# A change to a kernel

A Trainium2 kernel in Tile for eight cores. Each change is traced through the code before it is run; then its result is given, and at the end why.

## The inputs

From the reference program:

~~~python
kernel_name = 'mk_conv_seq_d2_conv_nchw384_r4_2826e3'
~~~

The reference program's inputs, by name, type and shape, before any split over the cores:

~~~text
x: bfloat16 [16, 96, 56, 56]
L0_conv_dw_w: bfloat16 [96, 1, 7, 7]
L0_conv_dw_b: bfloat16 [96]
L0_conv_ln_w: bfloat16 [96]
L0_conv_ln_b: bfloat16 [96]
L0_conv_w1: bfloat16 [96, 384]
L0_conv_b1: bfloat16 [384]
L0_conv_grn_gamma: bfloat16 [384]
L0_conv_grn_beta: bfloat16 [384]
L0_conv_w2: bfloat16 [384, 96]
L0_conv_b2: bfloat16 [96]
L1_conv_weight: bfloat16 [96, 1, 3, 3]
L1_conv_bias: bfloat16 [96]
~~~

## The kernel

This version passes the check below.

~~~python
import ml_dtypes
import numpy as np
from concourse import bass, mybir
from concourse.libnrt import PhysicalAddress, get_dma_mask_from_physical, logical_to_physical_core_id
BF = mybir.dt.bfloat16
F32 = mybir.dt.float32
I32 = mybir.dt.int32
AF = mybir.ActivationFunctionType
ALU = mybir.AluOpType
ET = mybir.EngineType
AX = mybir.AxisListType
HW = 3136
IMG = 96 * HW
Q = 65536.0
HALF = 0.5 - 2.0 ** -7
SETS = ((0, 9), (36, 5))
def input_shard_spec():
    return {"x": (("core_a", "core_b", "hbm"), None, None, None)}
def _consts():
    p = np.arange(128)
    k = p // 16 % 4
    m16 = p[:, None] % 16 == np.arange(16)[None]
    m32 = p[:, None] % 32 == np.arange(32)[None]
    ones8 = p[:, None] // 16 == np.arange(8)[None]
    ident = np.eye(128)
    one = np.ones((128, 96))
    dym = np.stack([(2 * k[:, None] + e - par) == np.arange(7)[None] for e in range(2) for par in range(2)], 1).reshape(128, 28)
    edge = np.stack([k >= 2, k >= 1, k >= 1, k <= 2, k <= 2, k <= 1], 1)
    return np.concatenate([a.astype(np.float32) for a in (m16, m32, ones8, ident, one, dym, edge)], axis=1).astype(ml_dtypes.bfloat16)
def rsqrt(nc, pool, v, shape, iters, name):
    P, W = shape
    y = pool.tile([P, W], F32, name=name + "_y", tag=f"ry{W}", bufs=2)
    t = pool.tile([P, W], F32, name=name + "_t", tag=f"rt{W}", bufs=2)
    nc.vector.tensor_scalar(out=t[:].bitcast(I32), in0=v.bitcast(I32), scalar1=1, scalar2=None, op0=ALU.logical_shift_right)
    nc.vector.tensor_scalar(out=y[:].bitcast(I32), in0=t[:].bitcast(I32), scalar1=-1.0, scalar2=float(0x5F3759DF), op0=ALU.mult, op1=ALU.add)
    for _ in range(iters):
        nc.vector.tensor_tensor(out=t[:], in0=y[:], in1=y[:], op=ALU.mult)
        nc.vector.scalar_tensor_tensor(out=t[:], in0=t[:], scalar=-0.5, in1=v, op0=ALU.mult, op1=ALU.mult)
        nc.vector.scalar_tensor_tensor(out=y[:], in0=t[:], scalar=1.5, in1=y[:], op0=ALU.add, op1=ALU.mult)
    return y
def kernel(tc, ins, outs):
    nc = tc.nc
    x, out = ins["x"], outs[0]
    G = [list(range(8))]
    def dap(name, off, dims):
        h = ins[name]
        return bass.AP(h.tensor if hasattr(h, "tensor") else h, off, dims)
    with tc.sbuf_pool(name="w", bufs=1) as wp, tc.sbuf_pool(name="d", bufs=1) as dp, \
            tc.psum_pool(name="ps", bufs=4) as pp, tc.psum_pool(name="ph", bufs=2) as ph, \
            tc.manual_schedule(engines={ET.PE, ET.Activation, ET.DVE, ET.SP}):
        rcv = [[[wp.tile([128, 8, 56 * r], BF, name=f"rcv{i}{h}{b}") for b in range(3)] for h, (_, r) in enumerate(SETS)] for i in range(2)]
        allrcv = [t[:] for i in rcv for h in i for t in h]
        def pbank(name):
            return pp.tile([128, 512], F32, name=name, tag="w")
        def pbank2(name):
            return ph.tile([128, 2, 512], F32, name=name, tag="h")
        C = _consts()
        cst = wp.tile([128, C.shape[1]], BF, name="cst")
        cdr = nc.inline_tensor(C)
        off = [0]
        def cut(n):
            off[0] += n
            return cst[:, off[0] - n:off[0]]
        m16, m32, ones8, ident, onesb, dym, edge = cut(16), cut(32), cut(8), cut(128), cut(96), cut(28), cut(6)
        XT = {}
        def mask(t, r0, r1, m):
            nc.gpsimd.tensor_tensor(out=t[:, r0:r1, :], in0=t[:, r0:r1, :], in1=m.unsqueeze(2).to_broadcast([128, r1 - r0, 56]), op=ALU.mult)
        def load_x(img, B, engs):
            t = dp.tile([128, 56, 56], BF, name=f"x_{img}_{B}", tag="x", bufs=6)
            XT[img, B] = t
            f = t[:].rearrange("p r w -> p (r w)")
            for bb in range(2):
                eng = engs[bb]
                base = img * IMG + (32 * B + 16 * bb) * HW
                lo, hi, q = 0, 56, 64 * bb
                first, last = (img, B, bb) == (0, 0, 0), (img, B, bb) == (1, 2, 1)
                if first:
                    lo = 3
                    nc.gpsimd.memset(t[0:64, 0:3, :], 0.0)
                if last:
                    hi = 53
                    nc.gpsimd.memset(t[64:128, 53:56, :], 0.0)
                eng.dma_start(out=f[q:q + 64, 56 * lo:56 * hi], in_=dap("x", base + 56 * (lo - 3), [[112, 4], [HW, 16], [1, 56 * (hi - lo)]]))
                if first:
                    eng.dma_start(out=f[32:64, 0:168], in_=dap("x", base + 56, [[112, 2], [HW, 16], [1, 168]]))
                    eng.dma_start(out=f[16:32, 56:168], in_=dap("x", base, [[HW, 16], [1, 112]]))
                if last:
                    eng.dma_start(out=f[64:96, 53 * 56:], in_=dap("x", base + 50 * 56, [[112, 2], [HW, 16], [1, 168]]))
                    eng.dma_start(out=f[96:112, 53 * 56:55 * 56], in_=dap("x", base + 54 * 56, [[HW, 16], [1, 112]]))
            mask(t, 0, 3, edge[:, 0:3])
            mask(t, 53, 56, edge[:, 3:6])
        def small(name, shape, dims, eng):
            t = wp.tile(shape, BF, name=name + "_s")
            eng.dma_start(out=t[:], in_=dap(name, 0, dims))
            return t
        def col(name, eng):
            return small(name, [96, 1], [[1, 96], [1, 1]], eng)
        def hid(name, eng):
            return small(name, [128, 3], [[1, 128], [128, 3]], eng)
        def f32(t, shape, name):
            f = wp.tile(shape, F32, name=name + "_f")
            nc.vector.tensor_copy(f[:], t[:])
            return f
        dwn = small("L0_conv_dw_w", [96, 7, 7], [[49, 96], [1, 49]], nc.sync)
        nc.scalar.dma_start(out=cst[:], in_=cdr[:, :])
        load_x(1, 0, (nc.sync, nc.scalar))
        dwbn = col("L0_conv_dw_b", nc.scalar)
        lnwn = col("L0_conv_ln_w", nc.scalar)
        w1n = small("L0_conv_w1", [96, 384], [[384, 96], [1, 384]], nc.scalar)
        load_x(1, 1, (nc.sync, nc.sync))
        load_x(1, 2, (nc.sync, nc.sync))
        cbn = col("L1_conv_bias", nc.scalar)
        lnb = col("L0_conv_ln_b", nc.scalar)
        b1n = hid("L0_conv_b1", nc.scalar)
        load_x(0, 0, (nc.sync, nc.sync))
        gamn = hid("L0_conv_grn_gamma", nc.sync)
        bet = hid("L0_conv_grn_beta", nc.sync)
        b2n = col("L0_conv_b2", nc.sync)
        cwn = small("L1_conv_weight", [96, 9], [[9, 96], [1, 9]], nc.sync)
        w2n = small("L0_conv_w2", [128, 3, 96], [[96, 128], [96 * 128, 3], [1, 96]], nc.sync)
        load_x(0, 1, (nc.sync, nc.sync))
        load_x(0, 2, (nc.sync, nc.sync))
        Xs = {}
        def load_xn(img):
            t = dp.tile([128, 56, 56], BF, name=f"xn{img}", tag="x", bufs=6)
            Xs[img] = t
            nc.sync.dma_start(out=t[0:96], in_=x[img])
            nc.gpsimd.tensor_scalar(out=t[0:96], in0=t[0:96], scalar1=Q, scalar2=None, op0=ALU.mult)
        pid = nc.sync.partition_id()
        is0 = pid == 0
        sel16 = wp.tile([96, 6, 8, 16], BF, name="sel16")
        nc.vector.tensor_copy(sel16[:], ident[0:96, 0:96].rearrange("p (b c) -> p b c", b=6).unsqueeze(2).to_broadcast([96, 6, 8, 16]))
        sel32 = wp.tile([96, 3, 4, 32], BF, name="sel32")
        def sel(t, b):
            return t[:, b].rearrange("p n k -> p (n k)")
        Wc = wp.tile([128, 3, 7, 2, 2, 16], BF, name="Wc")
        wps = pbank2("wps")
        dwf = dwn[:].rearrange("p a b -> p (a b)")
        for B in range(3):
            for bb in range(2):
                nc.tensor.matmul(wps[64 * bb:64 * bb + 64, 0, 49 * B:49 * B + 49], lhsT=sel16[:, 2 * B + bb, 0:4].rearrange("p n k -> p (n k)"), rhs=dwf, start=True, stop=True, tile_position=(0, 64 * bb))
        wv = wps[:, 0, 0:147].rearrange("p (b y x) -> p b x y", b=3, y=7)
        def dw_weights(B):
            pr = dp.tile([128, 4, 7, 7], F32, name=f"pr{B}", tag="pr", bufs=1)
            ws = dp.tile([128, 4, 7], F32, name=f"ws{B}", tag="ws", bufs=1)
            nc.vector.tensor_tensor(out=pr[:], in0=wv[:, B].unsqueeze(1).to_broadcast([128, 4, 7, 7]), in1=dym.rearrange("p (q y) -> p q y", q=4).unsqueeze(2).to_broadcast([128, 4, 7, 7]), op=ALU.mult)
            nc.vector.tensor_reduce(out=ws[:], in_=pr[:], axis=AX.X, op=ALU.add)
            nc.vector.tensor_tensor(
                out=Wc[:, B].rearrange("p x e a c -> p x (e a) c"),
                in0=ws[:].rearrange("p q x -> p x q").unsqueeze(3).to_broadcast([128, 7, 4, 16]),
                in1=m16.unsqueeze(1).unsqueeze(1).to_broadcast([128, 7, 4, 16]), op=ALU.mult)
        dw_weights(0)
        vps = pbank("vps")
        for b in range(6):
            nc.tensor.matmul(vps[:, b:b + 1], lhsT=sel(sel16, b), rhs=dwbn[:], start=True, stop=True)
        db8 = wp.tile([128, 6], F32, name="db8")
        nc.vector.tensor_copy(db8[:], vps[:, 0:6])
        dw_weights(1)
        dw_weights(2)
        W1q = wp.tile([128, 3, 384], BF, name="W1q")
        b1p = wp.tile([128, 3], F32, name="b1p")
        P = {}
        def setup_w1():
            lnw = f32(lnwn, [96, 1], "lnw")
            w1s = dp.tile([96, 384], F32, name="w1s", tag="sq", bufs=1)
            nc.vector.tensor_scalar(out=w1s[:], in0=w1n[:], scalar1=lnw[:, 0:1], scalar2=None, op0=ALU.mult)
            w1sb = dp.tile([96, 384], BF, name="w1sb", tag="w1c", bufs=2)
            nc.vector.tensor_copy(w1sb[:], w1s[:])
            nc.vector.tensor_copy(sel32[:], ident[0:96, 0:96].rearrange("p (b c) -> p b c", b=3).unsqueeze(2).to_broadcast([96, 3, 4, 32]))
            yield
            cs = pbank("cs")
            nc.tensor.matmul(cs[0:96, 0:384], lhsT=onesb[0:96, 0:96], rhs=w1sb[:], start=True, stop=True)
            w1c = dp.tile([96, 384], BF, name="w1c", tag="w1c", bufs=2)
            nc.vector.scalar_tensor_tensor(out=w1c[:], in0=cs[0:96, 0:384], scalar=-1.0 / 96, in1=w1s[:], op0=ALU.mult, op1=ALU.add)
            yield
            for b in range(3):
                q = pbank(f"w1q{b}")
                nc.tensor.matmul(q[:, 0:384], lhsT=sel(sel32, b), rhs=w1c[:], start=True, stop=True)
                nc.scalar.copy(W1q[:, b, :], q[:, 0:384])
            yield
        def setup_rest():
            q = pbank("q1")
            for h in range(3):
                nc.tensor.matmul(q[:, h:h + 1], lhsT=w1n[:, 128 * h:128 * h + 128], rhs=lnb[:], start=True, stop=True)
            for b in range(3):
                nc.tensor.matmul(q[:, 3 + b:4 + b], lhsT=sel(sel32, b), rhs=cbn[:], start=True, stop=True)
            for h in range(3):
                nc.tensor.matmul(q[0:96, 6:7], lhsT=w2n[:, h, :], rhs=bet[:, h:h + 1], start=h == 0, stop=h == 2)
            b1 = f32(b1n, [128, 3], "b1")
            gam = f32(gamn, [128, 3], "gam")
            b2 = f32(b2n, [96, 1], "b2")
            cw = f32(cwn, [96, 9], "cw")
            nc.vector.tensor_tensor(out=b1p[:], in0=q[:, 0:3], in1=b1[:], op=ALU.add)
            b2p = wp.tile([96, 1], F32, name="b2p")
            nc.vector.tensor_tensor(out=b2p[:], in0=q[0:96, 6:7], in1=b2[:], op=ALU.add)
            nc.vector.tensor_scalar(out=b2p[:], in0=b2p[:], scalar1=Q, scalar2=-HALF, op0=ALU.mult, op1=ALU.add)
            bi = wp.tile([128, 3], F32, name="bi")
            nc.vector.tensor_scalar(out=bi[:], in0=q[:, 3:6], scalar1=Q, scalar2=-HALF, op0=ALU.mult, op1=ALU.add)
            bq = wp.tile([128, 3], F32, name="bq")
            bqi = wp.tile([128, 3], I32, name="bqi")
            nc.vector.tensor_copy(bqi[:], bi[:])
            nc.vector.tensor_scalar(out=bq[:], in0=bqi[:], scalar1=1.0 / Q, scalar2=32767.0, op0=ALU.mult, op1=ALU.min)
            ab, pw, gg, sg = (wp.tile([96, 9], F32, name=n) for n in ("ab", "pw", "gg", "sg"))
            nc.vector.tensor_scalar(out=ab[:].bitcast(I32), in0=cw[:].bitcast(I32), scalar1=0x7FFFFFFF, scalar2=None, op0=ALU.bitwise_and)
            nc.vector.tensor_scalar(out=sg[:], in0=cw[:], scalar1=0.0, scalar2=None, op0=ALU.is_lt)
            nc.vector.tensor_scalar(out=ab[:], in0=ab[:], scalar1=2.0 ** -14, scalar2=1.0, op0=ALU.max, op1=ALU.min)
            nc.vector.scalar_tensor_tensor(out=sg[:], in0=cw[:], scalar=0.0, in1=sg[:], op0=ALU.is_gt, op1=ALU.subtract)
            nc.vector.tensor_scalar(out=pw[:].bitcast(I32), in0=ab[:].bitcast(I32), scalar1=0x7F800000, scalar2=None, op0=ALU.bitwise_and)
            nc.vector.scalar_tensor_tensor(out=gg[:], in0=pw[:], scalar=2.0 ** 0.5, in1=ab[:], op0=ALU.mult, op1=ALU.is_lt)
            nc.vector.scalar_tensor_tensor(out=pw[:], in0=gg[:], scalar=1.0, in1=pw[:], op0=ALU.add, op1=ALU.mult)
            nc.vector.tensor_tensor(out=pw[:], in0=pw[:], in1=sg[:], op=ALU.mult)
            W2d = wp.tile([96, 9, 32], BF, name="W2d")
            nc.vector.tensor_tensor(out=W2d[:], in0=pw[:].unsqueeze(2).to_broadcast([96, 9, 32]), in1=m32[0:96].unsqueeze(1).to_broadcast([96, 9, 32]), op=ALU.mult)
            P.update(gam=gam, b2p=b2p, bq=bq, W2d=W2d)
            yield
        onesf = wp.tile([128, 128], F32, name="onesf")
        nc.gpsimd.memset(onesf[:], 1.0)
        Z = wp.tile([96, 58, 56], BF, name="Z")
        nc.gpsimd.memset(Z[:, 0:1, :], 0.0)
        nc.gpsimd.memset(Z[:, 57:58, :], 0.0)
        S = []
        st = {}
        def conv1(img, wide):
            y = dp.tile([128, 6, 392], BF, name=f"y{img}", tag="y", bufs=2)
            D = dp.tile([128, 3, 2, 392], BF, name=f"D{img}", tag="D", bufs=2)
            if not S:
                S.append(pbank("S"))
            Sx = S[0][:, 128 * img:128 * img + 128]
            y2s = {}
            def stats(u):
                for q in range(2):
                    for t in range(4):
                        src = (y[:, u] if q == 0 else y2s[u][:])[:, 98 * t:98 * t + 98]
                        nc.tensor.matmul(Sx[0:98, 64 * q + 8 * t:64 * q + 8 * t + 8], lhsT=src, rhs=ones8, start=(u, t, q) == (0, 0, 0), stop=(u, t, q) == (5, 3, 1))
            steps = [(e, dx) for e in range(2) for dx in (3, 0, 1, 2, 4, 5, 6)]
            for B in range(3):
                if B < wide:
                    pt = pbank2(f"c1_{img}_{B}")
                    ps = [pt[:, bb] for bb in range(2)]
                else:
                    ps = [pbank(f"c1_{img}_{B}_{bb}")[:] for bb in range(2)]
                for n, (e, dx) in enumerate(steps):
                    w0, w1_ = max(0, 3 - dx), min(56, 59 - dx)
                    for j in range(4):
                        for bb in range(2):
                            P0 = 64 * bb
                            o = ps[bb][32 * j:32 * j + 32, 0:392].rearrange("p (i w) -> p i w", w=56)[:, :, w0:w1_]
                            w = Wc[P0:P0 + 64, B, dx, e].rearrange("p a c -> p (a c)")
                            r = XT[img, B][P0:P0 + 64, 14 * j + e:14 * j + 14:2, w0 + dx - 3:w1_ + dx - 3]
                            nc.tensor.matmul(o, lhsT=w, rhs=r, start=n == 0, stop=n == 13, tile_position=(P0, 32 * j))
                    if n == 6:
                        if B:
                            stats(2 * B - 2)
                            stats(2 * B - 1)
                        yield
                for bb in range(2):
                    u = 2 * B + bb
                    nc.scalar.activation(y[:, u, :], ps[bb][:, 0:392], AF.Identity, bias=db8[:, u:u + 1])
                    y2s[u] = dp.tile([128, 392], BF, name=f"y2_{img}_{u}", tag="y2", bufs=2)
                    nc.vector.tensor_tensor(out=y2s[u][:], in0=y[:, u, :], in1=y[:, u, :], op=ALU.mult)
                nc.vector.tensor_copy(D[:, B], y[:, 2 * B:2 * B + 2, :])
                if B == 2:
                    for j in range(4):
                        lo, hi = 32 * j, 32 * j + 16
                        nc.sync.dma_start(out=D[hi:hi + 16, :, 0, :], in_=y[lo:hi, 1:6:2, :])
                        nc.sync.dma_start(out=D[lo:hi, :, 1, :], in_=y[hi:hi + 16, 0:6:2, :])
                yield
            stats(4)
            stats(5)
            mu2 = dp.tile([98, 32], F32, name=f"mu2{img}", tag="mu2", bufs=2)
            var = dp.tile([98, 32], F32, name=f"var{img}", tag="var", bufs=2)
            nc.scalar.activation(mu2[:], Sx[0:98, 0:32], AF.Square, scale=1.0 / 96)
            nc.vector.scalar_tensor_tensor(out=var[:], in0=Sx[0:98, 64:96], scalar=1.0 / 96, in1=mu2[:], op0=ALU.mult, op1=ALU.subtract)
            nc.vector.tensor_scalar(out=var[:], in0=var[:], scalar1=0.0, scalar2=1e-6, op0=ALU.max, op1=ALU.add)
            rs = rsqrt(nc, dp, var[:], (98, 32), 2, f"ln{img}")
            rx = [dp.tile([98, 4, 4, 32], BF, name=f"rx{img}{a}", tag="rx", bufs=2) for a in range(2)]
            rv = rs[:].rearrange("p (t j a) -> p a t j", t=4, a=2)
            for a in range(2):
                nc.vector.tensor_copy(rx[a][:], rv[:, a].unsqueeze(3).to_broadcast([98, 4, 4, 32]))
            yield
            R = pbank2(f"R{img}")
            for a in range(2):
                for t in range(4):
                    nc.tensor.matmul(R[:, a, 98 * t:98 * t + 98], lhsT=rx[a][:, t].rearrange("p j c -> p (j c)"), rhs=ident[0:98, 0:98], start=True, stop=True)
                Rb = dp.tile([128, 392], BF, name=f"Rb{img}{a}", tag="Rb", bufs=2)
                nc.scalar.copy(Rb[:], R[:, a, 0:392])
                for B in range(3):
                    nc.vector.tensor_tensor(out=D[:, B, a], in0=D[:, B, a], in1=Rb[:], op=ALU.mult)
            st[img, "D"] = D
            yield
        def pw1(img):
            D = st[img, "D"]
            g = dp.tile([128, 3, 4, 2, 392], BF, name=f"g{img}", tag="g", bufs=2)
            st[img, "g"] = g
            ss = dp.tile([128, 3, 4], F32, name=f"ss{img}", tag="ss", bufs=2)
            for h in range(3):
                for a in range(2):
                    tl = [pbank2(f"h{img}_{h}_{a}_{k}") for k in range(2)]
                    for B in range(3):
                        for j in range(4):
                            nc.tensor.matmul(tl[j // 2][:, j % 2, 0:392], lhsT=W1q[32 * j:32 * j + 32, B, 128 * h:128 * h + 128], rhs=D[32 * j:32 * j + 32, B, a, :], start=B == 0, stop=B == 2, tile_position=(32 * j, 0))
                    for k in range(2):
                        nc.scalar.activation(g[:, h, 2 * k:2 * k + 2, a, :], tl[k][:, :, 0:392], AF.Gelu, bias=b1p[:, h:h + 1])
                    for k in range(2):
                        go = g[:, h, 2 * k:2 * k + 2, a, :]
                        acc = ss[:, h, 2 * a + k:2 * a + k + 1]
                        act = k == 1 and a == 1
                        sq = dp.tile([128, 2, 392], BF, name=f"sq{img}_{h}_{a}_{k}", tag="sqa" if act else "sq", bufs=1)
                        if act:
                            nc.scalar.activation(sq[:], go, AF.Square, accum_out=acc)
                        else:
                            nc.vector.scalar_tensor_tensor(out=sq[:], in0=go, scalar=1.0, in1=go, op0=ALU.mult, op1=ALU.mult, accum_out=acc)
                    yield
            s1 = dp.tile([128, 3], F32, name=f"s1{img}", tag="s1", bufs=2)
            nc.vector.tensor_reduce(out=s1[:], in_=ss[:], axis=AX.X, op=ALU.add)
            rr = rsqrt(nc, dp, s1[:], (128, 3), 2, f"gr{img}")
            gx = dp.tile([128, 3], F32, name=f"gx{img}", tag="gx", bufs=2)
            nc.vector.tensor_tensor(out=gx[:], in0=s1[:], in1=rr[:], op=ALU.mult)
            yield
            tot = pbank(f"tot{img}")
            for h in range(3):
                nc.tensor.matmul(tot[:, 0:1], lhsT=onesf[:], rhs=gx[:, h:h + 1], start=h == 0, stop=h == 2)
            den = dp.tile([128, 1], F32, name=f"den{img}", tag="den", bufs=2)
            nc.vector.tensor_scalar(out=den[:], in0=tot[:, 0:1], scalar1=1.0 / 384, scalar2=1e-6, op0=ALU.mult, op1=ALU.add)
            nc.vector.reciprocal(den[:], den[:])
            sc = dp.tile([128, 3], F32, name=f"sc{img}", tag="sc", bufs=2)
            nc.vector.scalar_tensor_tensor(out=sc[:], in0=gx[:], scalar=den[:, 0:1], in1=P["gam"][:], op0=ALU.mult, op1=ALU.mult)
            nc.vector.tensor_scalar(out=sc[:], in0=sc[:], scalar1=1.0, scalar2=Q, op0=ALU.add, op1=ALU.mult)
            w2s = dp.tile([128, 3, 96], BF, name=f"w2s{img}", tag="w2s", bufs=2)
            for h in range(3):
                nc.vector.tensor_scalar(out=w2s[:, h, :], in0=w2n[:, h, :], scalar1=sc[:, h:h + 1], scalar2=None, op0=ALU.mult)
            st[img, "w2s"] = w2s
            yield
        def back(img, cc, onact):
            g, w2s = st[img, "g"], st[img, "w2s"]
            def zc(j, par):
                act = (j, par) in onact
                zp = pbank(f"z{img}_{j}_{par}")
                r0, r1 = 14 * j + par, 14 * j + 14
                xs = Xs[img][0:96, r0:r1:2, :]
                zv = zp[0:96, 0:392].rearrange("p (i w) -> p i w", w=56)
                for h in range(3):
                    nc.tensor.matmul(zp[0:96, 0:392], lhsT=w2s[:, h, :], rhs=g[:, h, j, par, :], start=h == 0, stop=h == 2 and not act)
                if act:
                    nc.tensor.matmul(zv, lhsT=ident[0:96, 0:96], rhs=xs, start=False, stop=True)
                t = dp.tile([96, 7, 56], I32, name=f"t{img}_{j}_{par}", tag="t", bufs=2)
                if act:
                    nc.scalar.activation(t[:], zv, AF.Identity, bias=P["b2p"][:, 0:1])
                else:
                    nc.vector.scalar_tensor_tensor(out=t[:], in0=zv, scalar=P["b2p"][:, 0:1], in1=xs, op0=ALU.add, op1=ALU.add)
                nc.vector.tensor_scalar(out=Z[:, 1 + r0:1 + r1:2, :], in0=t[:], scalar1=1.0 / Q, scalar2=32767.0, op0=ALU.mult, op1=ALU.min)
            taps = [(1, 1)] + [(dy, dx) for dy in range(3) for dx in range(3) if (dy, dx) != (1, 1)]
            def c2(hf):
                base, R = SETS[hf]
                c = [pbank(f"c2_{img}_{hf}_{b}") for b in range(3)]
                for n, (dy, dx) in enumerate(taps):
                    w0, w1_ = max(0, 1 - dx), min(56, 57 - dx)
                    for j in range(4):
                        for b in range(3):
                            o = c[b][32 * j:32 * j + 32, 0:56 * R].rearrange("p (i w) -> p i w", w=56)[:, :, w0:w1_]
                            r0 = base + R * j + dy
                            nc.tensor.matmul(o, lhsT=P["W2d"][32 * b:32 * b + 32, 3 * dy + dx, :], rhs=Z[32 * b:32 * b + 32, r0:r0 + R, w0 + dx - 1:w1_ + dx - 1], start=n == 0, stop=n == 8, tile_position=(32 * b, 32 * j))
                    if n == 4:
                        yield
                for b in range(3):
                    nc.scalar.activation(rcv[img][hf][b][:, 0, :], c[b][:, 0:56 * R], AF.Identity, bias=P["bq"][:, b:b + 1])
                for b in range(3):
                    send(cc, img, hf, b)
                yield
            for k in range(6):
                zc(k // 2, k % 2)
                yield
            yield from c2(0)
            for k in range(6, 8):
                zc(k // 2, k % 2)
                yield
            yield from c2(1)
        def send(cc, img, hf, b):
            base, R = SETS[hf]
            buf = rcv[img][hf][b]
            sem = cc.sems[6 * img + 3 * hf + b]
            for arm in tc.SwitchCoreId([ET.Pool], n=256):
                me = arm.logical % 8
                def phys(r):
                    return logical_to_physical_core_id(arm.logical - me + r, arm.node_id_4, trn_type="TRN2")
                dst, src = phys(0), int(arm) % 128
                pa = PhysicalAddress.from_phys(dst, node_id=arm.node_id_4)
                if me != 0:
                    cc.remote_dma(buf[:, me], buf[:, 0], remote_sem=sem, pid=pa.pnc, routing_id=pa.rid, dma_engine_mask=get_dma_mask_from_physical(src, dst))
                else:
                    if (img, hf, b) == (1, 0, 0):
                        cc.wait_entry_barrier(synchronizes=allrcv)
                    tot = sum(bin(get_dma_mask_from_physical(phys(r), dst)).count("1") for r in range(1, 8))
                    cc.wait_inc(sem, tot, acquire=[buf[:]])
            od = out.rearrange("(r i) (b c) h w -> i b c r (h w)", i=2, b=3)[img, b]
            for j in range(4):
                r0 = 56 * (base + R * j)
                nc.sync.dma_start(out=od[:, :, r0:r0 + 56 * R], in_=buf[32 * j:32 * j + 32], cond=is0)
        def run(*gens):
            for q in gens:
                for _ in q:
                    pass
        def take(q, n=1):
            for _ in range(n):
                next(q)
        with tc.collective(replica_groups=G, shared_outs=allrcv, sems=12) as cc:
            cA, cB, pA, pB = conv1(1, 3), conv1(0, 1), pw1(1), pw1(0)
            sw = setup_w1()
            load_xn(1)
            load_xn(0)
            take(sw)
            take(cA, 2)
            take(sw)
            take(cA)
            take(sw)
            take(cA)
            run(setup_rest())
            take(cA, 2)
            take(cB)
            take(cA)
            take(cB, 2)
            take(cA)
            run(cA)
            take(cB)
            take(pA)
            take(cB)
            take(pA)
            take(cB)
            take(pA)
            take(cB)
            take(pA, 2)
            take(cB)
            run(cB)
            take(pA, 2)
            take(pB)
            take(pA)
            run(pA)
            bA, bB = back(1, cc, ()), None
            take(pB)
            take(bA, 2)
            take(pB)
            take(bA, 4)
            take(pB)
            take(bA, 2)
            take(pB)
            take(bA, 2)
            take(pB)
            take(pB)
            take(bA, 2)
            run(bA)
            run(pB)
            run(back(0, cc, ((0, 0), (1, 0), (2, 0), (3, 0))))
~~~

## The check

Each version is built for the chip and then run in the instruction-level simulator with its race detector on. The run must end, and the outputs must be finite and agree with the reference within bounds. A version can fail by a data race, a semaphore race, a deadlock, NaN or inf, wrong values, a read of memory that it has not written, or a refusal by the build. The simulator fills memory that was never written with NaN and refuses most reads of bytes that still belong to an earlier tile. Tile gives a tile its slot at its first write; tiles of one tag take their slots in the order in which the code first writes them, while other ready work may be reordered; a deadlock over slots is found when the kernel is built.

## Change 1, to the kernel above

~~~diff
--- before.py
+++ after.py
@@ -21,7 +21,7 @@
     k = p // 16 % 4
     m16 = p[:, None] % 16 == np.arange(16)[None]
     m32 = p[:, None] % 32 == np.arange(32)[None]
-    ones8 = p[:, None] // 16 == np.arange(8)[None]
+    ones8 = p[:, None] // 32 * 2 + p[:, None] % 2 == np.arange(8)[None]
     ident = np.eye(128)
     one = np.ones((128, 96))
     dym = np.stack([(2 * k[:, None] + e - par) == np.arange(7)[None] for e in range(2) for par in range(2)], 1).reshape(128, 28)
@@ -125,48 +125,44 @@
             t = dp.tile([128, 56, 56], BF, name=f"xn{img}", tag="x", bufs=6)
             Xs[img] = t
             nc.sync.dma_start(out=t[0:96], in_=x[img])
-            nc.gpsimd.tensor_scalar(out=t[0:96], in0=t[0:96], scalar1=Q, scalar2=None, op0=ALU.mult)
         pid = nc.sync.partition_id()
         is0 = pid == 0
-        sel16 = wp.tile([96, 6, 8, 16], BF, name="sel16")
-        nc.vector.tensor_copy(sel16[:], ident[0:96, 0:96].rearrange("p (b c) -> p b c", b=6).unsqueeze(2).to_broadcast([96, 6, 8, 16]))
-        sel32 = wp.tile([96, 3, 4, 32], BF, name="sel32")
-        def sel(t, b):
-            return t[:, b].rearrange("p n k -> p (n k)")
-        Wc = wp.tile([128, 3, 7, 2, 2, 16], BF, name="Wc")
+        def rep(cols, dims):
+            return cols.to_broadcast(dims)
+        Wc = wp.tile([128, 3, 7, 2, 16, 2], BF, name="Wc")
         wps = pbank2("wps")
         dwf = dwn[:].rearrange("p a b -> p (a b)")
         for B in range(3):
             for bb in range(2):
-                nc.tensor.matmul(wps[64 * bb:64 * bb + 64, 0, 49 * B:49 * B + 49], lhsT=sel16[:, 2 * B + bb, 0:4].rearrange("p n k -> p (n k)"), rhs=dwf, start=True, stop=True, tile_position=(0, 64 * bb))
+                nc.tensor.matmul(wps[64 * bb:64 * bb + 64, 0, 49 * B:49 * B + 49], lhsT=rep(ident[0:96, 32 * B + 16 * bb:32 * B + 16 * bb + 16].unsqueeze(1), [96, 4, 16]), rhs=dwf, start=True, stop=True, tile_position=(0, 64 * bb))
         wv = wps[:, 0, 0:147].rearrange("p (b y x) -> p b x y", b=3, y=7)
         def dw_weights(B):
             pr = dp.tile([128, 4, 7, 7], F32, name=f"pr{B}", tag="pr", bufs=1)
-            ws = dp.tile([128, 4, 7], F32, name=f"ws{B}", tag="ws", bufs=1)
+            ws = dp.tile([128, 7, 4], F32, name=f"ws{B}", tag="ws", bufs=1)
             nc.vector.tensor_tensor(out=pr[:], in0=wv[:, B].unsqueeze(1).to_broadcast([128, 4, 7, 7]), in1=dym.rearrange("p (q y) -> p q y", q=4).unsqueeze(2).to_broadcast([128, 4, 7, 7]), op=ALU.mult)
-            nc.vector.tensor_reduce(out=ws[:], in_=pr[:], axis=AX.X, op=ALU.add)
+            nc.vector.tensor_reduce(out=ws[:].rearrange("p x q -> p q x"), in_=pr[:], axis=AX.X, op=ALU.add)
             nc.vector.tensor_tensor(
-                out=Wc[:, B].rearrange("p x e a c -> p x (e a) c"),
-                in0=ws[:].rearrange("p q x -> p x q").unsqueeze(3).to_broadcast([128, 7, 4, 16]),
-                in1=m16.unsqueeze(1).unsqueeze(1).to_broadcast([128, 7, 4, 16]), op=ALU.mult)
+                out=Wc[:, B].rearrange("p x e c a -> p (x e) c a"),
+                in0=ws[:].rearrange("p x q -> p (x q)").rearrange("p (x a) -> p x a", a=2).unsqueeze(2).to_broadcast([128, 14, 16, 2]),
+                in1=m16.unsqueeze(1).unsqueeze(3).to_broadcast([128, 14, 16, 2]), op=ALU.mult)
         dw_weights(0)
-        vps = pbank("vps")
-        for b in range(6):
-            nc.tensor.matmul(vps[:, b:b + 1], lhsT=sel(sel16, b), rhs=dwbn[:], start=True, stop=True)
-        db8 = wp.tile([128, 6], F32, name="db8")
-        nc.vector.tensor_copy(db8[:], vps[:, 0:6])
         dw_weights(1)
         dw_weights(2)
+        db8 = wp.tile([128, 6], F32, name="db8")
+        def setup_db():
+            vps = pbank("vps")
+            for b in range(6):
+                nc.tensor.matmul(vps[:, b:b + 1], lhsT=rep(ident[0:96, 16 * b:16 * b + 16].unsqueeze(1).unsqueeze(3), [96, 4, 16, 2]), rhs=dwbn[:], start=True, stop=True)
+            nc.vector.tensor_copy(db8[:], vps[:, 0:6])
         W1q = wp.tile([128, 3, 384], BF, name="W1q")
         b1p = wp.tile([128, 3], F32, name="b1p")
         P = {}
         def setup_w1():
             lnw = f32(lnwn, [96, 1], "lnw")
-            w1s = dp.tile([96, 384], F32, name="w1s", tag="sq", bufs=1)
+            w1s = dp.tile([96, 384], F32, name="w1s", tag="sq", bufs=2)
             nc.vector.tensor_scalar(out=w1s[:], in0=w1n[:], scalar1=lnw[:, 0:1], scalar2=None, op0=ALU.mult)
             w1sb = dp.tile([96, 384], BF, name="w1sb", tag="w1c", bufs=2)
             nc.vector.tensor_copy(w1sb[:], w1s[:])
-            nc.vector.tensor_copy(sel32[:], ident[0:96, 0:96].rearrange("p (b c) -> p b c", b=3).unsqueeze(2).to_broadcast([96, 3, 4, 32]))
             yield
             cs = pbank("cs")
             nc.tensor.matmul(cs[0:96, 0:384], lhsT=onesb[0:96, 0:96], rhs=w1sb[:], start=True, stop=True)
@@ -175,15 +171,17 @@
             yield
             for b in range(3):
                 q = pbank(f"w1q{b}")
-                nc.tensor.matmul(q[:, 0:384], lhsT=sel(sel32, b), rhs=w1c[:], start=True, stop=True)
+                nc.tensor.matmul(q[:, 0:384], lhsT=rep(ident[0:96, 32 * b:32 * b + 32].rearrange("p (q c) -> p c q", q=2).unsqueeze(1), [96, 4, 16, 2]), rhs=w1c[:], start=True, stop=True)
                 nc.scalar.copy(W1q[:, b, :], q[:, 0:384])
             yield
+        half = wp.tile([128, 1], F32, name="half")
+        nc.gpsimd.memset(half[:], 0.5)
         def setup_rest():
             q = pbank("q1")
             for h in range(3):
                 nc.tensor.matmul(q[:, h:h + 1], lhsT=w1n[:, 128 * h:128 * h + 128], rhs=lnb[:], start=True, stop=True)
             for b in range(3):
-                nc.tensor.matmul(q[:, 3 + b:4 + b], lhsT=sel(sel32, b), rhs=cbn[:], start=True, stop=True)
+                nc.tensor.matmul(q[:, 3 + b:4 + b], lhsT=rep(ident[0:96, 32 * b:32 * b + 32].unsqueeze(1), [96, 4, 32]), rhs=cbn[:], start=True, stop=True)
             for h in range(3):
                 nc.tensor.matmul(q[0:96, 6:7], lhsT=w2n[:, h, :], rhs=bet[:, h:h + 1], start=h == 0, stop=h == 2)
             b1 = f32(b1n, [128, 3], "b1")
@@ -193,25 +191,30 @@
             nc.vector.tensor_tensor(out=b1p[:], in0=q[:, 0:3], in1=b1[:], op=ALU.add)
             b2p = wp.tile([96, 1], F32, name="b2p")
             nc.vector.tensor_tensor(out=b2p[:], in0=q[0:96, 6:7], in1=b2[:], op=ALU.add)
-            nc.vector.tensor_scalar(out=b2p[:], in0=b2p[:], scalar1=Q, scalar2=-HALF, op0=ALU.mult, op1=ALU.add)
             bi = wp.tile([128, 3], F32, name="bi")
             nc.vector.tensor_scalar(out=bi[:], in0=q[:, 3:6], scalar1=Q, scalar2=-HALF, op0=ALU.mult, op1=ALU.add)
-            bq = wp.tile([128, 3], F32, name="bq")
-            bqi = wp.tile([128, 3], I32, name="bqi")
-            nc.vector.tensor_copy(bqi[:], bi[:])
-            nc.vector.tensor_scalar(out=bq[:], in0=bqi[:], scalar1=1.0 / Q, scalar2=32767.0, op0=ALU.mult, op1=ALU.min)
+            nc.vector.tensor_scalar(out=b2p[:], in0=b2p[:], scalar1=Q, scalar2=-HALF, op0=ALU.mult, op1=ALU.add)
             ab, pw, gg, sg = (wp.tile([96, 9], F32, name=n) for n in ("ab", "pw", "gg", "sg"))
             nc.vector.tensor_scalar(out=ab[:].bitcast(I32), in0=cw[:].bitcast(I32), scalar1=0x7FFFFFFF, scalar2=None, op0=ALU.bitwise_and)
             nc.vector.tensor_scalar(out=sg[:], in0=cw[:], scalar1=0.0, scalar2=None, op0=ALU.is_lt)
             nc.vector.tensor_scalar(out=ab[:], in0=ab[:], scalar1=2.0 ** -14, scalar2=1.0, op0=ALU.max, op1=ALU.min)
             nc.vector.scalar_tensor_tensor(out=sg[:], in0=cw[:], scalar=0.0, in1=sg[:], op0=ALU.is_gt, op1=ALU.subtract)
+            bq = wp.tile([128, 3], F32, name="bq")
+            bqi = wp.tile([128, 3], I32, name="bqi")
+            nc.vector.tensor_copy(bqi[:], bi[:])
             nc.vector.tensor_scalar(out=pw[:].bitcast(I32), in0=ab[:].bitcast(I32), scalar1=0x7F800000, scalar2=None, op0=ALU.bitwise_and)
+            nc.vector.tensor_scalar(out=bq[:], in0=bqi[:], scalar1=1.0 / Q, scalar2=32767.0, op0=ALU.mult, op1=ALU.min)
             nc.vector.scalar_tensor_tensor(out=gg[:], in0=pw[:], scalar=2.0 ** 0.5, in1=ab[:], op0=ALU.mult, op1=ALU.is_lt)
             nc.vector.scalar_tensor_tensor(out=pw[:], in0=gg[:], scalar=1.0, in1=pw[:], op0=ALU.add, op1=ALU.mult)
-            nc.vector.tensor_tensor(out=pw[:], in0=pw[:], in1=sg[:], op=ALU.mult)
+            nc.vector.scalar_tensor_tensor(out=pw[:], in0=pw[:], scalar=1.0 / Q, in1=sg[:], op0=ALU.mult, op1=ALU.mult)
             W2d = wp.tile([96, 9, 32], BF, name="W2d")
             nc.vector.tensor_tensor(out=W2d[:], in0=pw[:].unsqueeze(2).to_broadcast([96, 9, 32]), in1=m32[0:96].unsqueeze(1).to_broadcast([96, 9, 32]), op=ALU.mult)
-            P.update(gam=gam, b2p=b2p, bq=bq, W2d=W2d)
+            w2q = wp.tile([128, 3, 96], F32, name="w2q")
+            nc.vector.tensor_scalar(out=w2q[:], in0=w2n[:], scalar1=Q, scalar2=None, op0=ALU.mult)
+            w2g = wp.tile([128, 3, 96], F32, name="w2g")
+            for h in range(3):
+                nc.vector.tensor_scalar(out=w2g[:, h, :], in0=w2q[:, h, :], scalar1=gam[:, h:h + 1], scalar2=None, op0=ALU.mult)
+            P.update(b2p=b2p, bq=bq, W2d=W2d, w2q=w2q, w2g=w2g)
             yield
         onesf = wp.tile([128, 128], F32, name="onesf")
         nc.gpsimd.memset(onesf[:], 1.0)
@@ -220,7 +223,7 @@
         nc.gpsimd.memset(Z[:, 57:58, :], 0.0)
         S = []
         st = {}
-        def conv1(img, wide):
+        def conv1(img, wide, lead):
             y = dp.tile([128, 6, 392], BF, name=f"y{img}", tag="y", bufs=2)
             D = dp.tile([128, 3, 2, 392], BF, name=f"D{img}", tag="D", bufs=2)
             if not S:
@@ -245,54 +248,73 @@
                         for bb in range(2):
                             P0 = 64 * bb
                             o = ps[bb][32 * j:32 * j + 32, 0:392].rearrange("p (i w) -> p i w", w=56)[:, :, w0:w1_]
-                            w = Wc[P0:P0 + 64, B, dx, e].rearrange("p a c -> p (a c)")
+                            w = Wc[P0:P0 + 64, B, dx, e].rearrange("p c a -> p (c a)")
                             r = XT[img, B][P0:P0 + 64, 14 * j + e:14 * j + 14:2, w0 + dx - 3:w1_ + dx - 3]
                             nc.tensor.matmul(o, lhsT=w, rhs=r, start=n == 0, stop=n == 13, tile_position=(P0, 32 * j))
+                    if n == 3:
+                        yield
                     if n == 6:
                         if B:
                             stats(2 * B - 2)
+                        yield
+                    if n == 10:
+                        if B:
                             stats(2 * B - 1)
                         yield
                 for bb in range(2):
                     u = 2 * B + bb
                     nc.scalar.activation(y[:, u, :], ps[bb][:, 0:392], AF.Identity, bias=db8[:, u:u + 1])
+                eng = nc.vector if lead or B == 2 else nc.gpsimd
+                for bb in range(2):
+                    u = 2 * B + bb
                     y2s[u] = dp.tile([128, 392], BF, name=f"y2_{img}_{u}", tag="y2", bufs=2)
-                    nc.vector.tensor_tensor(out=y2s[u][:], in0=y[:, u, :], in1=y[:, u, :], op=ALU.mult)
-                nc.vector.tensor_copy(D[:, B], y[:, 2 * B:2 * B + 2, :])
-                if B == 2:
-                    for j in range(4):
-                        lo, hi = 32 * j, 32 * j + 16
-                        nc.sync.dma_start(out=D[hi:hi + 16, :, 0, :], in_=y[lo:hi, 1:6:2, :])
-                        nc.sync.dma_start(out=D[lo:hi, :, 1, :], in_=y[hi:hi + 16, 0:6:2, :])
+                    eng.tensor_tensor(out=y2s[u][:], in0=y[:, u, :], in1=y[:, u, :], op=ALU.mult)
+                eng.tensor_copy(D[:, B], y[:, 2 * B:2 * B + 2, :])
+                nc.sync.dma_start(out=D[1:128:2, B, 0, :], in_=y[0:128:2, 2 * B + 1, :])
+                nc.sync.dma_start(out=D[0:128:2, B, 1, :], in_=y[1:128:2, 2 * B, :])
                 yield
             stats(4)
             stats(5)
+            yield
             mu2 = dp.tile([98, 32], F32, name=f"mu2{img}", tag="mu2", bufs=2)
             var = dp.tile([98, 32], F32, name=f"var{img}", tag="var", bufs=2)
             nc.scalar.activation(mu2[:], Sx[0:98, 0:32], AF.Square, scale=1.0 / 96)
             nc.vector.scalar_tensor_tensor(out=var[:], in0=Sx[0:98, 64:96], scalar=1.0 / 96, in1=mu2[:], op0=ALU.mult, op1=ALU.subtract)
             nc.vector.tensor_scalar(out=var[:], in0=var[:], scalar1=0.0, scalar2=1e-6, op0=ALU.max, op1=ALU.add)
-            rs = rsqrt(nc, dp, var[:], (98, 32), 2, f"ln{img}")
-            rx = [dp.tile([98, 4, 4, 32], BF, name=f"rx{img}{a}", tag="rx", bufs=2) for a in range(2)]
+            rs = dp.tile([98, 32], BF, name=f"rs{img}", tag="rs", bufs=2)
+            if lead:
+                nc.scalar.activation(mu2[:], var[:], AF.Sqrt)
+                with nc.allow_low_precision("bf16 scale"):
+                    nc.vector.reciprocal(rs[:], mu2[:])
+            else:
+                nc.vector.tensor_copy(rs[:], rsqrt(nc, dp, var[:], (98, 32), 2, f"ln{img}")[:])
+            yield
             rv = rs[:].rearrange("p (t j a) -> p a t j", t=4, a=2)
-            for a in range(2):
-                nc.vector.tensor_copy(rx[a][:], rv[:, a].unsqueeze(3).to_broadcast([98, 4, 4, 32]))
-            yield
-            R = pbank2(f"R{img}")
+            if lead:
+                Rt = pbank2(f"R{img}")
+                R = [Rt[:, a] for a in range(2)]
+            else:
+                R = [pbank(f"R{img}{a}")[:] for a in range(2)]
+            Rb = [dp.tile([128, 392], BF, name=f"Rb{img}{a}", tag="Rb", bufs=2) for a in range(2)]
             for a in range(2):
                 for t in range(4):
-                    nc.tensor.matmul(R[:, a, 98 * t:98 * t + 98], lhsT=rx[a][:, t].rearrange("p j c -> p (j c)"), rhs=ident[0:98, 0:98], start=True, stop=True)
-                Rb = dp.tile([128, 392], BF, name=f"Rb{img}{a}", tag="Rb", bufs=2)
-                nc.scalar.copy(Rb[:], R[:, a, 0:392])
+                    nc.tensor.matmul(R[a][:, 98 * t:98 * t + 98], lhsT=rep(rv[:, a, t].unsqueeze(2), [98, 4, 32]), rhs=ident[0:98, 0:98], start=True, stop=True)
+                nc.scalar.copy(Rb[a][:], R[a][:, 0:392])
+            yield
+            for a in range(2):
                 for B in range(3):
-                    nc.vector.tensor_tensor(out=D[:, B, a], in0=D[:, B, a], in1=Rb[:], op=ALU.mult)
+                    nc.vector.tensor_tensor(out=D[:, B, a], in0=D[:, B, a], in1=Rb[a][:], op=ALU.mult)
             st[img, "D"] = D
             yield
-        def pw1(img):
+        def pw1(img, pool_sq):
             D = st[img, "D"]
             g = dp.tile([128, 3, 4, 2, 392], BF, name=f"g{img}", tag="g", bufs=2)
             st[img, "g"] = g
-            ss = dp.tile([128, 3, 4], F32, name=f"ss{img}", tag="ss", bufs=2)
+            ss = dp.tile([128, 3, 5], F32, name=f"ss{img}", tag="ss", bufs=2)
+            s1 = dp.tile([128, 3], F32, name=f"s1{img}", tag="s1", bufs=2)
+            gx = dp.tile([128, 3], F32, name=f"gx{img}", tag="gx", bufs=2)
+            wg = dp.tile([128, 3, 96], F32, name=f"wg{img}", tag="wg", bufs=1)
+            late = []
             for h in range(3):
                 for a in range(2):
                     tl = [pbank2(f"h{img}_{h}_{a}_{k}") for k in range(2)]
@@ -302,36 +324,44 @@
                     for k in range(2):
                         nc.scalar.activation(g[:, h, 2 * k:2 * k + 2, a, :], tl[k][:, :, 0:392], AF.Gelu, bias=b1p[:, h:h + 1])
                     for k in range(2):
-                        go = g[:, h, 2 * k:2 * k + 2, a, :]
-                        acc = ss[:, h, 2 * a + k:2 * a + k + 1]
-                        act = k == 1 and a == 1
-                        sq = dp.tile([128, 2, 392], BF, name=f"sq{img}_{h}_{a}_{k}", tag="sqa" if act else "sq", bufs=1)
-                        if act:
-                            nc.scalar.activation(sq[:], go, AF.Square, accum_out=acc)
+                        c = 2 * a + k
+                        if (h, c) == (2, 3):
+                            sa, sd = (dp.tile([128, 392], BF, name=f"sq{img}{q}", tag="sqh", bufs=2) for q in "ad")
+                            nc.scalar.activation(sa[:], g[:, h, 3, a, :], AF.Square, accum_out=ss[:, h, 4:5])
+                            sq2(g[:, h, 2, a, :], ss[:, h, 3:4], sd, False)
                         else:
-                            nc.vector.scalar_tensor_tensor(out=sq[:], in0=go, scalar=1.0, in1=go, op0=ALU.mult, op1=ALU.mult, accum_out=acc)
+                            go = g[:, h, 2 * k:2 * k + 2, a, :]
+                            o = dp.tile([128, 2, 392], BF, name=f"sq{img}_{h}_{c}", tag="sq", bufs=2)
+                            f = sq2(go, ss[:, h, c:c + 1], o, (h, c) in pool_sq)
+                            if f:
+                                late.append(f)
+                    if a == 1:
+                        for f in late:
+                            f()
+                        late = []
+                        nc.vector.tensor_reduce(out=s1[:, h:h + 1], in_=ss[:, h, 0:5 if h == 2 else 4], axis=AX.X, op=ALU.add)
+                        nc.gpsimd.tensor_tensor(out=gx[:, h:h + 1], in0=s1[:, h:h + 1], in1=half[:], op=ALU.pow)
+                    if a == 0 and h:
+                        nc.vector.tensor_scalar(out=wg[:, h - 1, :], in0=P["w2g"][:, h - 1, :], scalar1=gx[:, h - 1:h], scalar2=None, op0=ALU.mult)
                     yield
-            s1 = dp.tile([128, 3], F32, name=f"s1{img}", tag="s1", bufs=2)
-            nc.vector.tensor_reduce(out=s1[:], in_=ss[:], axis=AX.X, op=ALU.add)
-            rr = rsqrt(nc, dp, s1[:], (128, 3), 2, f"gr{img}")
-            gx = dp.tile([128, 3], F32, name=f"gx{img}", tag="gx", bufs=2)
-            nc.vector.tensor_tensor(out=gx[:], in0=s1[:], in1=rr[:], op=ALU.mult)
-            yield
             tot = pbank(f"tot{img}")
             for h in range(3):
                 nc.tensor.matmul(tot[:, 0:1], lhsT=onesf[:], rhs=gx[:, h:h + 1], start=h == 0, stop=h == 2)
+            nc.vector.tensor_scalar(out=wg[:, 2, :], in0=P["w2g"][:, 2, :], scalar1=gx[:, 2:3], scalar2=None, op0=ALU.mult)
             den = dp.tile([128, 1], F32, name=f"den{img}", tag="den", bufs=2)
             nc.vector.tensor_scalar(out=den[:], in0=tot[:, 0:1], scalar1=1.0 / 384, scalar2=1e-6, op0=ALU.mult, op1=ALU.add)
             nc.vector.reciprocal(den[:], den[:])
-            sc = dp.tile([128, 3], F32, name=f"sc{img}", tag="sc", bufs=2)
-            nc.vector.scalar_tensor_tensor(out=sc[:], in0=gx[:], scalar=den[:, 0:1], in1=P["gam"][:], op0=ALU.mult, op1=ALU.mult)
-            nc.vector.tensor_scalar(out=sc[:], in0=sc[:], scalar1=1.0, scalar2=Q, op0=ALU.add, op1=ALU.mult)
             w2s = dp.tile([128, 3, 96], BF, name=f"w2s{img}", tag="w2s", bufs=2)
-            for h in range(3):
-                nc.vector.tensor_scalar(out=w2s[:, h, :], in0=w2n[:, h, :], scalar1=sc[:, h:h + 1], scalar2=None, op0=ALU.mult)
+            nc.vector.scalar_tensor_tensor(out=w2s[:], in0=wg[:], scalar=den[:, 0:1], in1=P["w2q"][:], op0=ALU.mult, op1=ALU.add)
             st[img, "w2s"] = w2s
             yield
-        def back(img, cc, onact):
+        def sq2(src, acc, o, onpool):
+            if not onpool:
+                nc.vector.scalar_tensor_tensor(out=o[:], in0=src, scalar=1.0, in1=src, op0=ALU.mult, op1=ALU.mult, accum_out=acc)
+                return None
+            nc.gpsimd.tensor_tensor(out=o[:], in0=src, in1=src, op=ALU.mult)
+            return lambda: nc.vector.tensor_scalar(out=o[:], in0=o[:], scalar1=1.0, scalar2=0.0, op0=ALU.mult, op1=ALU.add, accum_out=acc)
+        def back(img, cc, onact, onpool):
             g, w2s = st[img, "g"], st[img, "w2s"]
             def zc(j, par):
                 act = (j, par) in onact
@@ -339,16 +369,17 @@
                 r0, r1 = 14 * j + par, 14 * j + 14
                 xs = Xs[img][0:96, r0:r1:2, :]
                 zv = zp[0:96, 0:392].rearrange("p (i w) -> p i w", w=56)
+                if act:
+                    nc.tensor.matmul(zv, lhsT=ident[0:96, 0:96], rhs=xs, start=True, stop=False)
                 for h in range(3):
-                    nc.tensor.matmul(zp[0:96, 0:392], lhsT=w2s[:, h, :], rhs=g[:, h, j, par, :], start=h == 0, stop=h == 2 and not act)
-                if act:
-                    nc.tensor.matmul(zv, lhsT=ident[0:96, 0:96], rhs=xs, start=False, stop=True)
-                t = dp.tile([96, 7, 56], I32, name=f"t{img}_{j}_{par}", tag="t", bufs=2)
+                    nc.tensor.matmul(zp[0:96, 0:392], lhsT=w2s[:, h, :], rhs=g[:, h, j, par, :], start=h == 0 and not act, stop=h == 2)
+                t = dp.tile([96, 7, 56], I32, name=f"t{img}_{j}_{par}", tag="t", bufs=3)
                 if act:
                     nc.scalar.activation(t[:], zv, AF.Identity, bias=P["b2p"][:, 0:1])
                 else:
                     nc.vector.scalar_tensor_tensor(out=t[:], in0=zv, scalar=P["b2p"][:, 0:1], in1=xs, op0=ALU.add, op1=ALU.add)
-                nc.vector.tensor_scalar(out=Z[:, 1 + r0:1 + r1:2, :], in0=t[:], scalar1=1.0 / Q, scalar2=32767.0, op0=ALU.mult, op1=ALU.min)
+                eng = nc.gpsimd if (j, par) in onpool else nc.vector
+                eng.tensor_copy(Z[:, 1 + r0:1 + r1:2, :], t[:])
             taps = [(1, 1)] + [(dy, dx) for dy in range(3) for dx in range(3) if (dy, dx) != (1, 1)]
             def c2(hf):
                 base, R = SETS[hf]
@@ -367,14 +398,11 @@
                 for b in range(3):
                     send(cc, img, hf, b)
                 yield
-            for k in range(6):
-                zc(k // 2, k % 2)
-                yield
-            yield from c2(0)
-            for k in range(6, 8):
-                zc(k // 2, k % 2)
-                yield
-            yield from c2(1)
+            def zs():
+                for k in range(8):
+                    zc(k // 2, k % 2)
+                    yield
+            return zs(), c2(0), c2(1)
         def send(cc, img, hf, b):
             base, R = SETS[hf]
             buf = rcv[img][hf][b]
@@ -403,50 +431,72 @@
         def take(q, n=1):
             for _ in range(n):
                 next(q)
+        def scale(img):
+            t = Xs[img]
+            nc.vector.tensor_scalar(out=t[0:96], in0=t[0:96], scalar1=Q, scalar2=None, op0=ALU.mult)
         with tc.collective(replica_groups=G, shared_outs=allrcv, sems=12) as cc:
-            cA, cB, pA, pB = conv1(1, 3), conv1(0, 1), pw1(1), pw1(0)
+            dummy = wp.tile([128, 1], F32, name="dummy")
+            nc.scalar.activation(dummy[:], half[:], AF.Sqrt)
+            cA, cB = conv1(1, 3, True), conv1(0, 1, False)
             sw = setup_w1()
-            load_xn(1)
-            load_xn(0)
+            take(cA, 3)
+            setup_db()
+            take(cA)
             take(sw)
             take(cA, 2)
             take(sw)
+            take(cA, 2)
+            take(sw)
+            load_xn(1)
+            take(cA, 3)
+            run(setup_rest())
             take(cA)
-            take(sw)
-            take(cA)
-            run(setup_rest())
-            take(cA, 2)
-            take(cB)
+            scale(1)
+            take(cB, 2)
             take(cA)
             take(cB, 2)
             take(cA)
-            run(cA)
+            load_xn(0)
             take(cB)
-            take(pA)
+            take(cA)
             take(cB)
+            take(cA)
+            pA = pw1(1, ())
+            take(pA)
+            take(cB, 2)
+            take(pA)
+            take(cB, 2)
+            take(pA)
+            take(cB, 2)
             take(pA)
             take(cB)
+            scale(0)
             take(pA)
             take(cB)
-            take(pA, 2)
+            take(pA)
             take(cB)
-            run(cB)
-            take(pA, 2)
-            take(pB)
-            take(pA)
-            run(pA)
-            bA, bB = back(1, cc, ()), None
-            take(pB)
-            take(bA, 2)
-            take(pB)
-            take(bA, 4)
-            take(pB)
-            take(bA, 2)
-            take(pB)
-            take(bA, 2)
-            take(pB)
-            take(pB)
-            take(bA, 2)
-            run(bA)
-            run(pB)
-            run(back(0, cc, ((0, 0), (1, 0), (2, 0), (3, 0))))
+            take(cB)
+            pB = pw1(0, ())
+            take(pB)
+            take(pA)
+            ALL = [(j, p) for j in range(4) for p in range(2)]
+            zA, a0, a1 = back(1, cc, ALL[0::2], ALL[0:6])
+            take(zA, 2)
+            take(pB)
+            take(zA, 2)
+            take(pB)
+            take(zA, 2)
+            take(a0)
+            take(pB)
+            take(a0)
+            take(zA)
+            take(pB)
+            take(zA)
+            take(a1)
+            take(pB)
+            take(a1)
+            take(pB)
+            zB, b0, b1 = back(0, cc, ALL[0::2], ())
+            take(zB, 8)
+            run(b0)
+            run(b1)
~~~

### Trace

1. Hunks in order.
 - `ones8` now selects on `p // 32 * 2 + p % 2`.
 - `load_xn` loses its Pool scaling, and `scale(img)` on the Vector engine replaces it.
 - `sel16` and `sel32` go; `rep` gives step-0 views of `ident`.
 - `Wc` is reordered to (c, a) and `ws` to (x, q).
 - `vps`/`db8` move into `setup_db`.
 - Tag "sq" gets 2 slots, "t" 3; tags "sqh", "rs" and "wg" are new; "rx" and "sqa" go.
 - `half`, `w2q`, `w2g` and `dummy` are new, and `pw` is divided by Q.
 - `conv1` gets more yields, Pool work, stride-2 DMAs and a bf16 `rs`.
 - `pw1` gets `ss` with 5 columns, `pow` on Pool and `wg`.
 - `back` returns three generators, and the driver is rewritten.

2. Does the channel layout agree everywhere? `Wc` as "p c a -> p (c a)" puts conv output at partition 32j+2c+a. `ones8` maps this to column 2j+a, and `rv` unpacks "(t j a)", the same order. `db8` uses `[96, 4, 16, 2]`, so partition 32j+2c+a gets channel 16b+c. `W1q` uses "p (q c) -> p c q", so row 32j+2c+q holds channel 32b+16q+c. All agree.

3. D must hold channel half q at partition 2c+q with parity a. The copy `D[:, B] <- y[:, 2B:2B+2]` is right where q = a. `D[1:128:2, B, 0] <- y[0:128:2, 2B+1]` fills q=1, a=0, and `D[0:128:2, B, 1] <- y[1:128:2, 2B]` fills q=0, a=1. The two DMAs write disjoint bytes. Their overwrite of the copy is a dependency Tile tracks. The stride is in dim 0, and the operand is a DMA's, not a compute engine's.

4. `Wc` values: `pr` is (q, x, y), and the reduction over y goes through the view "p x q -> p q x", 4 by 7. Then "(x q)" with 28 entries splits to 14 by 2, so index x·2+e and a = parity, since `dym` orders q as 2e+par. The output view "(x e) c a" has strides 64 and 32, which merge. Shapes are [128,14,16,2] throughout.

5. The wide views have a zero step outside or inside, for example `rv[:, a, t].unsqueeze(2)` to [98,4,32]. Columns count 64 or 128, K is 96 or 98, and dim 0 steps one row. At most three free dims are used, within the 4-D pattern that the Trainium skill gives an operand. The contents equal what `sel16`, `sel32` and `rx` held.

6. Bank `S` is shared by both images, and `start` on image 0's first `stats` clears the bank's written bits. The Trainium skill states that this makes a half-done group overwrite. Is image 1 finished by then? Yields per B are n=3, 6, 10 and end, so 12 for three B, then stats 4 and 5 (13), rs (14), R (15), D (16). cA advances 3, 4, 6, 8, 11, 12, then 13 after cB reaches 2. cB reaches 4, 5, and only then 6, where `stats(0)` runs with B=1. All of image 1's matmuls precede image 0's start on PE.

7. Do the generators run out? cA: 3+1+2+2+3+1+1+1+1+1 = 16. cB: 2+2+1+1+2+2+2+1+1+1+1 = 16. pA has six loop yields and one last: 7 takes. pB: 1, then 2 to 7. zA takes 8; a0 and a1 take 2 each, which includes their sends. `back(1, ...)` reads `st[1,"w2s"]` after pA's seventh take, and `back(0, ...)` after pB's seventh. No StopIteration.

8. Reads before writes. `setup_db` comes after cA's third yield and the bias read follows at the fourth. `w2g` is made at `run(setup_rest())`, before pA begins. `gx[:, h-1]` is written at a=1 and read at the next h's a=0. `wg[:, 2]` is written before `w2s`. For h=2, c=3 splits into columns 3 and 4 and the sum takes 0:5; other h sum 0:4. `half` has its memset. `late` stays empty because `pool_sq` is `()`.

9. Slots. "wg" has one: image 0 writes it first at pB's third take, after pA's seventh used image 1's. "y2" has two: cA's u=4,5 are read at cA 13, before cB's u=0,1 at cB 4. "x": `xn1` takes `x_1_0`'s slot after cA 8, `xn0` takes `x_1_1`'s. No cycle appears.

10. PSUM. "h": cB's B=0 tile ends at cB 4, R1 comes at cA 15, then pA's pairs. "w": S plus two conv banks leaves one; R0 takes two after that. `c2` holds three and only pw1 work, on "h", runs between its halves. `tot` for image 0 comes after a1's second take.

11. Pool now waits in `send` on core 0 and also computes `gx` for image 0. Can that close a cycle? Core 0 waits for the other cores' image 1 sends, which depend on nothing image 0 produces on core 0. SP has issued every D copy before its first output DMA. Pool delay only.

12. The new Pool operands: y, `y2s`, D, s1, `half`, gx, t and Z are all SBUF, so the PSUM ban is not met. `ALU.pow` on Pool over fp32 gives the square root; the Trainium skill does not say more about it. The bf16 reciprocal stands under `allow_low_precision`.

13. Arithmetic. Z now holds t unscaled and `pw` carries 1/Q; a power of two commutes with bf16 rounding. The dropped clamp at 32767 rounds to 32768 in bf16 anyway. `wg*den + w2q` equals w2·Q·(1 + gam·gx·den). `rs` in bf16 matches the rounding that `rx` had. In `zc` the identity matmul holds the start and h=2 the stop, one group.

14. Space: x 37632, rcv 75264, g 37632, y and D 18816 give 169344. Z, weights and constants, with `w2q` and `w2g`, bring 186336, and the dp tags about 204800. Small columns add near 1300: about 206100 of about 212,800, over 5 KiB free.

15. No fault was found. The riskiest access is the shared `S` bank across interleaved images, closed by `take(cA)` to yield 13 preceding cB's sixth. Residual doubt lies in the builder's acceptance of broadcast stationary views and of Pool `pow`. The forecast is a pass.

Verdict before the run: it passes the check (chance of passing: 80 in 100).

### Result

The version was refused by the build.

~~~text
AssertionError: matmul: the stationary operand (lhsT) lowers to [[314, 96], [0, 4], [1, 16]], which must be a [K, M] pattern with exactly one free dimension (got 3 dims including the partition dim); slice or rearrange lhsT so its free dims merge (the compiler back end: "RHS AP can only have one free dimension")
~~~

## Trying a fix

The message rejects a stationary operand with free dims [0, 4], [1, 16]; only one is allowed. That pattern is the first `wps` matmul's `rep(ident[0:96, ...].unsqueeze(1), [96, 4, 16])`: row step 314 over 96 partitions, a repeat of 4 at step 0, then 16 columns. Steps 0 and 1 do not merge. The line that sets it off is `return cols.to_broadcast(dims)`; the copies into `sel16`, `sel32` and `rx` used to make such operands contiguous. Step 5 checked only the general 4-D pattern. The same slip stands in `vps`, `w1q`, the `cbn` matmul and the `R` matmuls, all through `rep`. A repair has to supply 64 or 128 adjacent columns. Copying inside `rep` mends all five places and keeps the new column orders.

~~~diff
--- before.py
+++ after.py
@@ -128,6 +128,10 @@
         pid = nc.sync.partition_id()
         is0 = pid == 0
+        nrep = [0]
         def rep(cols, dims):
-            return cols.to_broadcast(dims)
+            nrep[0] += 1
+            t = dp.tile(list(dims), BF, name=f"rep{nrep[0]}", tag="rep", bufs=2)
+            nc.vector.tensor_copy(t[:], cols.to_broadcast(dims))
+            return t[:].rearrange("p a b -> p (a b)" if len(dims) == 3 else "p a b c -> p (a b c)")
         Wc = wp.tile([128, 3, 7, 2, 16, 2], BF, name="Wc")
         wps = pbank2("wps")
~~~

Each `rep` tile is dense, so its free dims merge into one of 64 or 128 columns. The copy has at most three free dims and stays in bf16. Two slots cost 512 bytes per partition against over 5 KiB estimated free. Each copy precedes its matmul in program order, and a slot's earlier reader comes before that, so no cycle forms. The larger risk is a fault hidden behind this refusal, chiefly `pow` on Pool. Chance of passing: 72 in 100.

The patched version passed the check.

The run confirms that `rep` was the only obstacle to the build, and that the patched version, Pool `pow` included, passes; it was not run on a chip. The patch cures the fault for the check. It gives up the copy-free views: 34 Vector copies share two slots. For the `R` matmuls alone, a copy per parity before the loop, as the passing kernel makes into `rx`, would also serve. "Step 5 checked only" is false: it also compared "The contents". "64 or 128 adjacent columns" is stricter than the message, which asks for one free dimension and does not ask that its step be 1.

## Why change 1 failed

The rule that decides the case is the message's own: a stationary operand is a [K, M] pattern "with exactly one free dimension". Two free pairs with counts above 1 merge only where the outer step equals the inner step times the inner count, so a zero step never merges with a step that is not zero.

Before the change `tensor_copy`, whose input may broadcast, wrote the repeats into `sel16`, `sel32` and `rx`. The stationary slices of those tiles were contiguous, so their free dims merged.

On a chip. The build refuses this version, so no program exists and nothing reaches a chip.

The trace in hindsight. Step 5 went wrong. It visited the right lines and counted the free dims, then called them "within the 4-D pattern that the Trainium skill gives an operand". That layout is the general encoding of an operand; it was assumed to grant every operand role as many free dims. "The contents equal what `sel16`, `sel32` and `rx` held" compared values, not layout. It is also false for `vps` and `w1q`: their new views interleave the columns as step 2 describes, an order that the old `sel16` and `sel32` did not hold.

The printed code pointed the other way. In the passing kernel the multi-dimensional stationary slices are flattened from contiguous storage: `return t[:, b].rearrange("p n k -> p (n k)")`, `rx[a][:, t].rearrange("p j c -> p (j c)")`, `rearrange("p a c -> p (a c)")`. The moving operand `r` keeps several free dims. That contrast, and the existence of tiles that only repeat columns, called for a merge test.

Step 15 named "broadcast stationary views" as a doubt yet left it unresolved. Step 11 has a false premise: `cc.wait_inc`, as called in `send`, only announces a count and holds no engine, so Pool does not wait on it; core 0's later reads of `buf` do. Its finding of no cycle stands, since the patched version keeps those lines and passed. The yield counts and the bank `S` order in steps 6 and 7 hold on recount.

To carry over. When a change replaces a copied selector tile by a broadcast view as `lhsT`, write out the [step, count] pairs and check that the free ones merge into one. A zero step with a count above 1 does not merge with a step-1 run of more than one element. That `tensor_copy` takes such a view, or that a moving operand keeps several free dims, does not make it legal as `lhsT`.
